# A change to a kernel

A Trainium2 kernel in raw Bass. Each change is traced through the code before it is run; then its result is given, and at the end why.

## The inputs

The reference program's inputs, by name, type and shape:

~~~text
x: float32 [64, 64, 128]
ctx_1024: float32 [64, 64, 128]
g_xattn: float32 [1]
g_ffn: float32 [1]
L0_xattn_ln1_g: float32 [128]
L0_xattn_ln1_b: float32 [128]
L0_xattn_ln2_g: float32 [128]
L0_xattn_ln2_b: float32 [128]
L0_xattn_Wq: float32 [128, 128]
L0_xattn_Wk: float32 [128, 128]
L0_xattn_Wv: float32 [128, 128]
L0_xattn_Wfc: float32 [128, 128]
L0_ffn_Wg: float32 [128, 8]
L0_ffn_Ws1: float32 [128, 256]
L0_ffn_Ws3: float32 [128, 256]
L0_ffn_Ws2: float32 [256, 128]
L0_ffn_We1: float32 [8, 128, 256]
L0_ffn_We3: float32 [8, 128, 256]
L0_ffn_We2: float32 [8, 256, 128]
~~~

## The kernel

This version passes the check below. Parts that the changes do not touch are left out, as marked.

~~~python
from contextlib import ExitStack
import concourse.bass as bass
from concourse import mybir
ALU = mybir.AluOpType
ACT = mybir.ActivationFunctionType
AX_X = mybir.AxisListType.X
F32 = mybir.dt.float32
F32R = mybir.dt.float32r
P = 128
EPS = 1e-5
def gated_attention_and_experts(nc, x, ctx_in, g_xattn, g_ffn, ln1_g, ln1_b, ln2_g, ln2_b,
                                wq, wk, wv, wfc, wg, ws1, ws3, ws2, we1, we3, we2, out):
    B, L, D = x.shape
    E, _, F = we1.shape
    HEADS = 16
    HD = D // HEADS
    SCALE = float(HD) ** -0.5
    NT = B * L // P
    HG = HEADS // 2
    CG = HG * HD
    NE = E + 1
    FH = F // P
    CH = 4
    NC = NT // CH
    CT = CH * P
    UP = 2 * F
    WUP = NE * UP
    WALL = WUP + NE * FH * D
    WSL = WALL // NT
    VW = 2 * HD + 2
    NHP = HEADS // 2
# ... lines 32 to 35 left out
    with ExitStack() as stack:
        def sb(name, shape, dt=F32):
            return stack.enter_context(nc.sbuf_tensor(name, shape, dt))
        def sem(name):
            return stack.enter_context(nc.semaphore(name))
        x_sb = sb("x_sb", [P, NT, D])
        c_sb = sb("c_sb", [P, NT, D])
        w_raw = sb("w_raw", [P, WALL])
        w_hi = sb("w_hi", [P, WALL], F32R)
        w_lo = sb("w_lo", [P, WALL], F32R)
        xT_hi = sb("xT_hi", [P, NC, CT], F32R)
        xT_lo = sb("xT_lo", [P, NC, CT], F32R)
# ... lines 48 to 50 left out
        wfc_sb = sb("wfc_sb", [P, D])
# ... lines 52 to 58 left out
        ident = sb("ident", [P, P])
# ... lines 60 to 62 left out
        mv = sb("mv", [P, 2, 2, 2])
        var_eps = sb("var_eps", [P, 2])
        var_x = sb("var_x", [P, 1])
        var_x_eps = sb("var_x_eps", [P, 1])
        rstd_x = sb("rstd_x", [P, 1])
        scale_in = sb("scale_in", [P, 2, 2])
        var2_eps = sb("var2_eps", [P, 1])
        minus_half = sb("minus_half", [P, 2])
        eps = sb("eps", [P, 2])
        norm = sb("norm", [P, 2, 2, D])
# ... lines 73 to 76 left out
        q_blk = sb("q_blk", [P, 2, 2, P])
        v_mov = sb("v_mov", [P, 2, NHP, 2, VW])
        row_max = sb("row_max", [P, 2, HEADS])
        prob = sb("prob", [P, 2, HEADS, L])
        probT = sb("probT", [P, 2, NHP, P])
        inv_sum = sb("inv_sum", [P, NHP, 2])
        attn = sb("attn", [P, 2, D])
        attnT = sb("attnT", [P, 2, D])
        stats2 = sb("stats2", [P, 6])
        mv2 = sb("mv2", [P, 2, 2])
        rs2 = sb("rs2", [P, 2])
        xn2 = sb("xn2", [P, 2, D])
        gt = sb("gt", [P, NT, E])
        gt2 = sb("gt2", [P, NT, E])
        pick1 = sb("pick1", [P, NT, E])
        pick2 = sb("pick2", [P, NT, E])
        key = sb("key", [P, NT, E])
# ... lines 94 to 101 left out
        h_hi = sb("h_hi", [P, 2, FH, CT], F32R)
        h_lo = sb("h_lo", [P, 2, FH, CT], F32R)
        ps = stack.enter_context(nc.psum_tensor("ps", [P, 8, 512], F32))
        p_in = ps[:, 0, 0:2 * D].rearrange("p (a d) -> p a d", a=2)
        p_kq = ps[:, 1, 0:4 * L].rearrange("p (a l) -> p a l", a=4)
        p_v = ps[:, 1, 256:256 + 2 * CG].rearrange("p (a h d) -> p a h d", a=2, d=HD)
        p_s = ps[:, 2:4, :].rearrange("p g (h k) -> p (g h) k", k=L)
        p_pT = ps[:, 4:6, :]
        p_o = ps[:, 6, 0:NHP * 2 * VW].rearrange("p (h b v) -> p h b v", h=NHP, b=2)
        p_out = ps[:, 7, 0:D]
# ... lines 112 to 115 left out
        w_all_in = sem("w_all_in")
# ... lines 117 to 121 left out
        v_static = sem("v_static")
# ... lines 123 to 125 left out
        aggr_done = sem("aggr_done")
        scale_step = sem("scale_step")
        scale_ready = sem("scale_ready")
        var2_done = sem("var2_done")
        norm_ready = sem("norm_ready")
        norm_turned = sem("norm_turned")
        sT_ready = sem("sT_ready")
        kqv_ready = sem("kqv_ready")
        k_out = sem("k_out")
        kqv_out = sem("kqv_out")
        k_masked = sem("k_masked")
        s_ready = sem("s_ready")
        max_done = sem("max_done")
        s_shifted = sem("s_shifted")
        exp_done = sem("exp_done")
        prob_turned = sem("prob_turned")
        probT_a = sem("probT_a")
        probT_b = sem("probT_b")
        o_ready = sem("o_ready")
        inv_done = sem("inv_done")
        attn_ready = sem("attn_ready")
        attn_turned = sem("attn_turned")
        attnT_ready = sem("attnT_ready")
        fc_ready = sem("fc_ready")
        x2_ready = sem("x2_ready")
        stats2_done = sem("stats2_done")
        aggr2_done = sem("aggr2_done")
        rs2_done = sem("rs2_done")
        xn2_ready = sem("xn2_ready")
        xn2_turned = sem("xn2_turned")
        xT_hi_ready = sem("xT_hi_ready")
        xT_lo_ready = sem("xT_lo_ready")
        w_hi_ready = sem("w_hi_ready")
        w_split = sem("w_split")
# ... lines 160 to 173 left out
        FIRST, LAST = -3, NT + 3
        LOOP_FROM = 4
        LOOP_TO = LOOP_FROM + 2 * ((NT - 3 - LOOP_FROM) // 2)
        def attention_steps(eng, step):
            for t in range(FIRST, LOOP_FROM):
                step(t, t % 2)
            with eng.Fori(0, (LOOP_TO - LOOP_FROM) // 2) as j:
                for u in range(2):
                    step(j * 2 + (LOOP_FROM + u), (LOOP_FROM + u) % 2)
            for t in range(LOOP_TO, LAST + 1):
                step(t, t % 2)
        def within(i):
            return not isinstance(i, int) or 0 <= i < NT
        def reused(i, n=2):
            return not isinstance(i, int) or i >= n
        UNITS = 2 * NE
        def expert_units(eng, first, unit):
            first()
            with eng.Fori(0, NC // 2 - 1) as j:
                for n in range(UNITS):
                    unit(j, n, True)
            for n in range(UNITS):
                unit(NC // 2 - 1, n, n < UNITS - 1)
        def chunk_of(j, n):
            return j * 2 + n // NE
        def w_up(w, e, which, f):
            at = e * UP + which * F + f * P
            return w[:, at:at + P]
        def w_down(w, e, f):
            at = WUP + (e * FH + f) * D
            return w[:, at:at + D]
        def xT_tile(t, i):
            flat = t[:, :, :].rearrange("p c t -> p (c t)")
            return flat[:, i * P:(i + 1) * P] if isinstance(i, int) else flat[:, bass.ts(i, P)]
        @block.sync
        def _(sp):
            q = NT // 4
            sp.dma_start(c_sb[:, 0:q, :], ct[:, 0:q, :]).then_inc(c_in[0], 16)
            sp.dma_start(x_sb[:, 0:q, :], xt[:, 0:q, :]).then_inc(x_in[0], 16)
            for k in range(1, 4):
                sp.dma_start(c_sb[:, k * q:(k + 1) * q, :], ct[:, k * q:(k + 1) * q, :]).then_inc(c_in[k], 16)
                sp.dma_start(x_sb[:, k * q:(k + 1) * q, :], xt[:, k * q:(k + 1) * q, :]).then_inc(x_in[k], 16)
            up = w_raw[:, 0:WUP].rearrange("p (e w f) -> p e w f", e=NE, w=2)
            down = w_raw[:, WUP:WALL].rearrange("p (e d) -> p e d", e=NE * FH)
            sp.dma_start(up[:, 0:E, 0, :], we1.rearrange("e d f -> d e f")).then_inc(w_all_in, 16)
            sp.dma_start(up[:, 0:E, 1, :], we3.rearrange("e d f -> d e f")).then_inc(w_all_in, 16)
            sp.dma_start(up[:, E, 0, :], ws1).then_inc(w_all_in, 16)
            sp.dma_start(up[:, E, 1, :], ws3).then_inc(w_all_in, 16)
            sp.dma_start(down[:, 0:E * FH, :], we2.rearrange("e (h f) d -> f (e h) d", f=P)).then_inc(w_all_in, 16)
            sp.dma_start(down[:, E * FH:NE * FH, :], ws2.rearrange("(h f) d -> f h d", f=P)).then_inc(w_all_in, 16)
            with sp.Fori(0, NC) as c:
                sp.wait_ge(acc_done, (c + 1) * (NE * CH))
                sp.dma_start(ot[:, bass.ts(c, CH), :], x_sb[:, bass.ts(c, CH), :]).then_inc(out_done, 16)
            sp.wait_ge(out_done, 16 * NC)
        @block.gpsimd
        def _(pool):
# ... lines 230 to 249 left out
            SC = 6
            def step(t, b):
                i = t + 3
                m = 1 - b
                if within(i):
                    pool.wait_ge(aggr_done, i + 1)
                    if reused(i):
                        pool.wait_ge(norm_ready, i - 1)
                    at = i * SC + 1
                    pool.tensor_tensor(var_eps[:, :], mv[:, m, :, 1], eps[:, :], ALU.add).then_inc(scale_step, 1)
                    pool.wait_ge(scale_step, at + 1)
                    pool.tensor_tensor(scale_in[:, m, :], var_eps[:, :], minus_half[:, :],
                                       ALU.pow).then_inc(scale_step, 1)
                    pool.wait_ge(scale_step, at + 2)
                    one = scale_in[:, m, 1:2]
                    pool.tensor_tensor(var_x[:, :], mv[:, m, 1, 1:2], one, ALU.mult).then_inc(scale_step, 1)
                    pool.wait_ge(scale_step, at + 3)
                    pool.tensor_tensor(var_x[:, :], var_x[:, :], one, ALU.mult).then_inc(scale_step, 1)
                    pool.wait_ge(scale_step, at + 4)
                    pool.tensor_tensor(var_x_eps[:, :], var_x[:, :], eps[:, 0:1], ALU.add).then_inc(scale_step, 1)
                    pool.wait_ge(scale_step, at + 5)
                    pool.tensor_tensor(rstd_x[:, :], var_x_eps[:, :], minus_half[:, 0:1],
                                       ALU.pow).then_inc(scale_step, 1)
                    pool.wait_ge(scale_step, at + 6)
                    pool.tensor_tensor(one, rstd_x[:, :], one, ALU.mult).then_inc(scale_ready, 1)
                    pool.wait_ge(scale_ready, i + 1)
                i = t - 2
                if within(i):
                    pool.wait_ge(aggr2_done, i + 1)
                    pool.tensor_tensor(var2_eps[:, :], mv2[:, b, 1:2], eps[:, 0:1], ALU.add).then_inc(var2_done, 1)
                    pool.wait_ge(var2_done, i + 1)
                    if reused(i):
                        pool.wait_ge(xn2_ready, i - 1)
                    pool.tensor_tensor(rs2[:, b:b + 1], var2_eps[:, :], minus_half[:, 0:1],
                                       ALU.pow).then_inc(rs2_done, 1)
                    pool.wait_ge(rs2_done, i + 1)
                i = t + 1
                if within(i):
                    pool.wait_ge(k_out, i + 1)
                    if reused(i):
                        pool.wait_ge(s_ready, i - 1)
                    shape = [P, 2, HG, L]
                    pool.tensor_tensor(k_mask[:, m, :, :, :],
                                       k_st[:, m, :, :].unsqueeze(2).broadcast_to(shape),
                                       head_mask[:, :].unsqueeze(1).unsqueeze(3).broadcast_to(shape),
                                       ALU.mult).then_inc(k_masked, 1)
                if within(t):
                    if isinstance(t, int) and t == 0:
                        pool.wait_ge(w_all_in, 96)
                    s = slice(t * WSL, (t + 1) * WSL) if isinstance(t, int) else bass.ts(t, WSL)
                    pool.tensor_copy(w_hi[:, s], w_raw[:, s]).then_inc(w_hi_ready, 1)
                    pool.wait_ge(w_hi_ready, t + 1)
                    pool.tensor_tensor(w_lo[:, s], w_raw[:, s], w_hi[:, s].bitcast(F32),
                                       ALU.subtract).then_inc(w_split, 1)
            attention_steps(pool, step)
            def low(j, n, f):
                u = j * UNITS + n
                m = n % 2
                pool.wait_ge(h_hi_done, u * FH + f + 1)
                pool.tensor_tensor(h_lo[:, m, f, :], h[:, f, :], h_hi[:, m, f, :].bitcast(F32),
                                   ALU.subtract).then_inc(h_lo_done, 1)
            def unit(j, n, more):
                if more:
                    for f in range(FH):
                        low(j, n + 1, f)
            expert_units(pool, lambda: [low(0, 0, f) for f in range(FH)], unit)
        @block.scalar
        def _(act):
# ... lines 318 to 326 left out
            def step(t, b):
                i = t - 2
                if within(i):
                    act.wait_ge(attn_turned, i + 1)
                    if reused(i):
                        act.wait_ge(fc_ready, i - 1)
                    act.activation(attnT[:, b, :], p_out, ACT.Copy).then_inc(attnT_ready, 1)
                i = t + 1
                m = 1 - b
                if within(i):
                    act.wait_ge(norm_turned, i + 1)
                    if reused(i):
                        act.wait_ge(kqv_ready, i - 1)
                    act.activation(sT[:, m, :], p_in[:, 0, :], ACT.Identity, bias=ln_sb[:, 1:2], scale=ln_sb[:, 0:1])
                    act.activation(tT[:, m, :], p_in[:, 1, :], ACT.Identity, bias=ln_sb[:, 3:4],
                                   scale=ln_sb[:, 2:3]).then_inc(sT_ready, 1)
                i = t - 1
                if within(i):
                    act.wait_ge(prob_turned, i + 1)
                    if reused(i):
                        act.wait_ge(o_ready, i - 1)
                    act.activation(probT[:, m, 0:NHP // 2, :].rearrange("p h q -> p (h q)"), p_pT[:, 0, :],
                                   ACT.Copy).then_inc(probT_a, 1)
                i = t + 1
                if within(i):
                    act.wait_ge(kqv_ready, i + 1)
                    if reused(i):
                        act.wait_ge(k_masked, i - 1)
                        act.wait_ge(s_ready, i - 1)
                        act.wait_ge(o_ready, i - 1)
                    act.activation(k_st[:, m, :, :], p_kq[:, 0:2, :], ACT.Copy).then_inc(k_out, 1)
                    if isinstance(i, int) and i == 0:
                        act.wait_ge(v_static, 1)
                    for s in range(2):
                        r = slice(L * s, L * s + L)
                        act.activation(q_blk[r, m, :, r], p_kq[r, 2:4, :], ACT.Copy)
                    for s in range(2):
                        r = slice(L * s, L * s + L)
                        last = act.activation(v_mov[r, m, :, :, HD * s:HD * s + HD],
                                              p_v[r, :, :, :].rearrange("p a h d -> p h a d"), ACT.Copy)
                    last.then_inc(kqv_out, 1)
                if within(t):
                    act.wait_ge(s_shifted, t + 1)
                    act.activation(prob[:, b, :, :], prob[:, b, :, :], ACT.Exp, scale=SCALE).then_inc(exp_done, 1)
                i = t - 4
                if within(i):
                    act.wait_ge(xn2_turned, i + 1)
                    act.activation(xT_tile(xT_hi, i), p_out, ACT.Copy).then_inc(xT_hi_ready, 1)
# ... lines 375 to 392 left out
            def unit(j, n, more):
                if more:
                    hidden(j, n + 1)
            expert_units(act, lambda: hidden(0, 0), unit)
        @block.vector
        def _(dve):
# ... lines 399 to 403 left out
            def step(t, b):
                m = 1 - b
                i = t + 3
                if within(i):
                    if reused(i, 1):
                        dve.wait_ge(aggr_done, i)
                    if reused(i):
                        dve.wait_ge(norm_ready, i - 1)
                i = t - 2
                if within(i):
                    if reused(i, 1):
                        dve.wait_ge(aggr2_done, i)
                    if reused(i):
                        dve.wait_ge(xn2_ready, i - 1)
                if within(t):
                    dve.wait_ge(s_ready, t + 1)
                    if reused(t):
                        dve.wait_ge(prob_turned, t - 1)
                    dve.tensor_reduce(row_max[:, b, :], p_s, AX_X, ALU.max).then_inc(max_done, 1)
                    dve.wait_ge(max_done, t + 1)
                    dve.tensor_tensor(prob[:, b, :, :], p_s,
                                      row_max[:, b, :].unsqueeze(2).broadcast_to([P, HEADS, L]),
                                      ALU.subtract).then_inc(s_shifted, 1)
                i = t - 1
                if within(i):
                    dve.wait_ge(prob_turned, i + 1)
                    if reused(i):
                        dve.wait_ge(o_ready, i - 1)
                    dve.tensor_copy(probT[:, m, NHP // 2:NHP, :].rearrange("p h q -> p (h q)"),
                                    p_pT[:, 1, :]).then_inc(probT_b, 1)
                i = t - 2
                if within(i):
                    dve.wait_ge(fc_ready, i + 1)
                    if isinstance(i, int) and i == 0:
                        dve.wait_ge(gate_ready, 1)
                    dve.scalar_tensor_tensor(out=x_sb[:, i, :], in0=p_out, scalar=gate[:, 0:1], in1=x_sb[:, i, :],
                                             op0=ALU.mult, op1=ALU.add).then_inc(x2_ready, 1)
                    dve.wait_ge(x2_ready, i + 1)
                i = t - 3
                if within(i):
                    dve.wait_ge(rs2_done, i + 1)
                    if reused(i):
                        dve.wait_ge(xn2_turned, i - 1)
                    dve.tensor_scalar(xn2[:, m, :], x_sb[:, i, :], mv2[:, m, 0:1], rs2[:, m:m + 1], ALU.subtract,
                                      ALU.mult).then_inc(xn2_ready, 1)
                i = t - 2
# ... lines 450 to 452 left out
                if within(i):
# ... lines 454 to 460 left out
                    dve.bn_stats(stats[:, 0, :], c_sb[:, i, :])
                    dve.bn_stats(stats[:, 1, :], x_sb[:, i, :]).then_inc(stats_done, 1)
                if within(t - 2):
                    dve.wait_ge(stats2_done, t - 1)
# ... lines 465 to 473 left out
                if within(t - 2):
                    dve.bn_aggr(mv2[:, b, :], stats2[:, :]).then_inc(aggr2_done, 1)
# ... lines 476 to 489 left out
                i = t - 4
                if within(i):
                    dve.wait_ge(xT_hi_ready, i + 1)
                    dve.tensor_tensor(xT_tile(xT_lo, i), p_out, xT_tile(xT_hi, i).bitcast(F32),
                                      ALU.subtract).then_inc(xT_lo_ready, 1)
                i = t + 2
                if within(i):
                    dve.wait_ge(scale_ready, i + 1)
                    if reused(i):
                        dve.wait_ge(norm_turned, i - 1)
                    dve.tensor_scalar(norm[:, b, 0, :], c_sb[:, i, :], mv[:, b, 0, 0:1], scale_in[:, b, 0:1],
                                      ALU.subtract, ALU.mult)
                    dve.tensor_scalar(norm[:, b, 1, :], x_sb[:, i, :], mv[:, b, 1, 0:1], scale_in[:, b, 1:2],
                                      ALU.subtract, ALU.mult).then_inc(norm_ready, 1)
# ... lines 504 to 508 left out
            def then(instruction):
                count[0] += 1
                instruction.then_inc(route, 1)
                dve.wait_ge(route, count[0])
            full = [P, NT, E]
            def spread(v):
                return v[:, :].unsqueeze(2).broadcast_to(full)
# ... lines 516 to 539 left out
            def hidden(j, n):
                u = j * UNITS + n
                first = isinstance(j, int) and j == 0
                for f in range(FH):
                    dve.wait_ge(u_ready, u * FH + f + 1)
                    dve.wait_ge(silu_done, u * FH + f + 1)
                    if not (first and n == 0):
                        dve.wait_ge(h_lo_done, (u - 1) * FH + f + 1)
                    dve.tensor_tensor(h[:, f, :], ps[:, 2 * f + 1, :], sg[:, f, :], ALU.mult).then_inc(h_done, 1)
# ... lines 549 to 564 left out
        def _(pe):
            pe.wait_ge(consts_ready, 1)
            pe.wait_ge(w_in, 64)
            def step(t, b):
                m = 1 - b
                if within(t):
                    pe.wait_ge(kqv_out, t + 1)
# ... lines 572 to 578 left out
                i = t - 2
                if within(i):
                    pe.wait_ge(attn_ready, i + 1)
                    if reused(i, 3):
                        pe.wait_ge(xT_lo_ready, i - 2)
                    pe.transpose(p_out, attn[:, b, :], ident[:, :]).then_inc(attn_turned, 1)
                i = t + 1
                if within(i):
                    pe.wait_ge(norm_ready, i + 1)
                    if reused(i, 1):
                        pe.wait_ge(sT_ready, i)
                    pe.transpose(p_in[:, 0, :], norm[:, m, 0, :], ident[:, :])
                    pe.transpose(p_in[:, 1, :], norm[:, m, 1, :], ident[:, :]).then_inc(norm_turned, 1)
                i = t - 1
                if within(i):
                    pe.wait_ge(exp_done, i + 1)
                    if reused(i, 1):
                        pe.wait_ge(probT_a, i)
                        pe.wait_ge(probT_b, i)
                    flat = prob[:, m, :, :].rearrange("p h k -> p (h k)")
                    for hp in range(NHP):
                        last = pe.transpose(ps[:, 4 + hp // 4, (hp % 4) * P:(hp % 4 + 1) * P],
                                            flat[:, hp * P:(hp + 1) * P], ident[:, :])
                    last.then_inc(prob_turned, 1)
                i = t - 2
                if within(i):
                    pe.wait_ge(attnT_ready, i + 1)
                    pe.matmul(p_out, attnT[:, b, :], wfc_sb[:, :], start=True, stop=True).then_inc(fc_ready, 1)
                i = t + 1
                if within(i):
                    pe.wait_ge(sT_ready, i + 1)
                    if reused(i, 1):
                        pe.wait_ge(kqv_out, i)
# ... lines 612 to 622 left out
                i = t - 1
                if within(i):
                    pe.wait_ge(probT_a, i + 1)
                    pe.wait_ge(probT_b, i + 1)
# ... lines 627 to 632 left out
                i = t - 4
                if within(i):
                    pe.wait_ge(xn2_ready, i + 1)
                    if within(i + 2):
                        pe.wait_ge(x2_ready, i + 3)
                    else:
                        pe.wait_ge(xT_lo_ready, i)
                    pe.transpose(p_out, xn2[:, b, :], ident[:, :]).then_inc(xn2_turned, 1)
# ... lines 641 to 687 left out
_INS = ['x', 'ctx_1024', 'g_xattn', 'g_ffn', 'L0_xattn_ln1_g', 'L0_xattn_ln1_b', 'L0_xattn_ln2_g', 'L0_xattn_ln2_b',
        'L0_xattn_Wq', 'L0_xattn_Wk', 'L0_xattn_Wv', 'L0_xattn_Wfc', 'L0_ffn_Wg', 'L0_ffn_Ws1', 'L0_ffn_Ws3',
        'L0_ffn_Ws2', 'L0_ffn_We1', 'L0_ffn_We3', 'L0_ffn_We2']
_OUTS = [((64, 64, 128), 'float32')]
def kernel(**inputs):
# ... lines 693 to 698 left out
    for name in _INS:
        a = _np.ascontiguousarray(inputs[name])
        arrays[f"in_{name}_dram"] = a
        args.append(nc.dram_tensor(f"in_{name}_dram", a.shape, _mybir.dt.from_np(a.dtype), kind="ExternalInput").ap())
    for i, (shape, dtype) in enumerate(_OUTS):
        dt = _mybir.dt.from_np(_np.dtype(dtype))
        args.append(nc.dram_tensor(f"out_{i}_dram", shape, dt, kind="ExternalOutput").ap())
# ... lines 706 to 710 left out
~~~

## The check

Each version is built for the chip and then run in the instruction-level simulator with its race detector on. The run must end, and the outputs must be finite and agree with the reference within bounds. A version can fail by a data race, a semaphore race, a deadlock, NaN or inf, wrong values, a read of memory that it has not written, or a refusal by the build. The simulator fills memory that was never written with NaN and refuses most reads of bytes that still belong to an earlier tile.

## Change 1, to the kernel above

~~~diff
--- before.py
+++ after.py
@@ -63,10 +63,9 @@
         mv = sb("mv", [P, 2, 2, 2])
         var_eps = sb("var_eps", [P, 2])
         var_x = sb("var_x", [P, 1])
-        var_x_eps = sb("var_x_eps", [P, 1])
-        rstd_x = sb("rstd_x", [P, 1])
+        var_b_eps = sb("var_b_eps", [P, 2])
+        rstd_b = sb("rstd_b", [P, 2])
         scale_in = sb("scale_in", [P, 2, 2])
-        var2_eps = sb("var2_eps", [P, 1])
         minus_half = sb("minus_half", [P, 2])
         eps = sb("eps", [P, 2])
         norm = sb("norm", [P, 2, 2, D])
@@ -85,12 +84,8 @@
         stats2 = sb("stats2", [P, 6])
         mv2 = sb("mv2", [P, 2, 2])
         rs2 = sb("rs2", [P, 2])
+        xT_f32 = sb("xT_f32", [P, 2, D])
         xn2 = sb("xn2", [P, 2, D])
-        gt = sb("gt", [P, NT, E])
-        gt2 = sb("gt2", [P, NT, E])
-        pick1 = sb("pick1", [P, NT, E])
-        pick2 = sb("pick2", [P, NT, E])
-        key = sb("key", [P, NT, E])
         order = sb("order", [P, E])
         top1 = sb("top1", [P, NT])
         top2 = sb("top2", [P, NT])
@@ -99,10 +94,13 @@
         wgt = sb("wgt", [P, NT, NE])
         sg = c_sb[:, 0:FH * CH, :].rearrange("p (f c) d -> p f (c d)", f=FH)
         h = c_sb[:, FH * CH:2 * FH * CH, :].rearrange("p (f c) d -> p f (c d)", f=FH)
+        gt, gt2, pick1, pick2, key = (
+            c_sb[:, k:k + 2, :].rearrange("p a (t e) -> p (a t) e", e=E) for k in range(2 * FH * CH, 2 * FH * CH + 10, 2))
         h_hi = sb("h_hi", [P, 2, FH, CT], F32R)
         h_lo = sb("h_lo", [P, 2, FH, CT], F32R)
         ps = stack.enter_context(nc.psum_tensor("ps", [P, 8, 512], F32))
         p_in = ps[:, 0, 0:2 * D].rearrange("p (a d) -> p a d", a=2)
+        p_x2 = ps[:, 0, 2 * D:3 * D]
         p_kq = ps[:, 1, 0:4 * L].rearrange("p (a l) -> p a l", a=4)
         p_v = ps[:, 1, 256:256 + 2 * CG].rearrange("p (a h d) -> p a h d", a=2, d=HD)
         p_s = ps[:, 2:4, :].rearrange("p g (h k) -> p (g h) k", k=L)
@@ -127,6 +125,7 @@
         scale_step = sem("scale_step")
         scale_ready = sem("scale_ready")
         var2_done = sem("var2_done")
+        tail_step = sem("tail_step")
         norm_ready = sem("norm_ready")
         norm_turned = sem("norm_turned")
         sT_ready = sem("sT_ready")
@@ -139,8 +138,7 @@
         s_shifted = sem("s_shifted")
         exp_done = sem("exp_done")
         prob_turned = sem("prob_turned")
-        probT_a = sem("probT_a")
-        probT_b = sem("probT_b")
+        probT_done = sem("probT_done")
         o_ready = sem("o_ready")
         inv_done = sem("inv_done")
         attn_ready = sem("attn_ready")
@@ -150,6 +148,7 @@
         x2_ready = sem("x2_ready")
         stats2_done = sem("stats2_done")
         aggr2_done = sem("aggr2_done")
+        xT_f32_ready = sem("xT_f32_ready")
         rs2_done = sem("rs2_done")
         xn2_ready = sem("xn2_ready")
         xn2_turned = sem("xn2_turned")
@@ -171,8 +170,8 @@
         y_ready = sem("y_ready")
         acc_done = sem("acc_done")
         block = stack.enter_context(nc.Block())
-        FIRST, LAST = -3, NT + 3
-        LOOP_FROM = 4
+        FIRST, LAST = -3, NT + 4
+        LOOP_FROM = 5
         LOOP_TO = LOOP_FROM + 2 * ((NT - 3 - LOOP_FROM) // 2)
         def attention_steps(eng, step):
             for t in range(FIRST, LOOP_FROM):
@@ -205,6 +204,8 @@
         def xT_tile(t, i):
             flat = t[:, :, :].rearrange("p c t -> p (c t)")
             return flat[:, i * P:(i + 1) * P] if isinstance(i, int) else flat[:, bass.ts(i, P)]
+        def w_slice(t):
+            return slice(t * WSL, (t + 1) * WSL) if isinstance(t, int) else bass.ts(t, WSL)
         @block.sync
         def _(sp):
             q = NT // 4
@@ -249,40 +250,51 @@
             pool.wait_ge(scale_step, 1)
             SC = 6
             def step(t, b):
-                i = t + 3
                 m = 1 - b
+                i = t + 2
+                i2 = t - 4
                 if within(i):
                     pool.wait_ge(aggr_done, i + 1)
                     if reused(i):
                         pool.wait_ge(norm_ready, i - 1)
                     at = i * SC + 1
-                    pool.tensor_tensor(var_eps[:, :], mv[:, m, :, 1], eps[:, :], ALU.add).then_inc(scale_step, 1)
+                    one = scale_in[:, b, 1:2]
+                    pool.tensor_tensor(var_eps[:, :], mv[:, b, :, 1], eps[:, :], ALU.add).then_inc(scale_step, 1)
                     pool.wait_ge(scale_step, at + 1)
-                    pool.tensor_tensor(scale_in[:, m, :], var_eps[:, :], minus_half[:, :],
+                    pool.tensor_tensor(scale_in[:, b, :], var_eps[:, :], minus_half[:, :],
                                        ALU.pow).then_inc(scale_step, 1)
                     pool.wait_ge(scale_step, at + 2)
-                    one = scale_in[:, m, 1:2]
-                    pool.tensor_tensor(var_x[:, :], mv[:, m, 1, 1:2], one, ALU.mult).then_inc(scale_step, 1)
+                    pool.tensor_tensor(var_x[:, :], mv[:, b, 1, 1:2], one, ALU.mult).then_inc(scale_step, 1)
                     pool.wait_ge(scale_step, at + 3)
                     pool.tensor_tensor(var_x[:, :], var_x[:, :], one, ALU.mult).then_inc(scale_step, 1)
                     pool.wait_ge(scale_step, at + 4)
-                    pool.tensor_tensor(var_x_eps[:, :], var_x[:, :], eps[:, 0:1], ALU.add).then_inc(scale_step, 1)
+                    pool.tensor_tensor(var_b_eps[:, 0:1], var_x[:, :], eps[:, 0:1], ALU.add).then_inc(scale_step, 1)
+                if within(i2):
+                    pool.wait_ge(aggr2_done, i2 + 1)
+                    pool.tensor_tensor(var_b_eps[:, 1:2], mv2[:, b, 1:2], eps[:, 0:1], ALU.add).then_inc(var2_done, 1)
+                    pool.wait_ge(var2_done, i2 + 1)
+                if within(i):
                     pool.wait_ge(scale_step, at + 5)
-                    pool.tensor_tensor(rstd_x[:, :], var_x_eps[:, :], minus_half[:, 0:1],
+                    cols = slice(0, 2 if within(i2) else 1)
+                    pool.tensor_tensor(rstd_b[:, cols], var_b_eps[:, cols], minus_half[:, cols],
                                        ALU.pow).then_inc(scale_step, 1)
                     pool.wait_ge(scale_step, at + 6)
-                    pool.tensor_tensor(one, rstd_x[:, :], one, ALU.mult).then_inc(scale_ready, 1)
+                    pool.tensor_tensor(one, rstd_b[:, 0:1], one, ALU.mult).then_inc(scale_ready, 1)
                     pool.wait_ge(scale_ready, i + 1)
-                i = t - 2
-                if within(i):
-                    pool.wait_ge(aggr2_done, i + 1)
-                    pool.tensor_tensor(var2_eps[:, :], mv2[:, b, 1:2], eps[:, 0:1], ALU.add).then_inc(var2_done, 1)
-                    pool.wait_ge(var2_done, i + 1)
-                    if reused(i):
-                        pool.wait_ge(xn2_ready, i - 1)
-                    pool.tensor_tensor(rs2[:, b:b + 1], var2_eps[:, :], minus_half[:, 0:1],
-                                       ALU.pow).then_inc(rs2_done, 1)
-                    pool.wait_ge(rs2_done, i + 1)
+                elif within(i2):
+                    pool.tensor_tensor(rstd_b[:, 1:2], var_b_eps[:, 1:2], minus_half[:, 1:2],
+                                       ALU.pow).then_inc(tail_step, 1)
+                    pool.wait_ge(tail_step, i2 - (NT - 6) + 1)
+                if within(i2):
+                    if reused(i2):
+                        pool.wait_ge(xn2_ready, i2 - 1)
+                    pool.tensor_copy(rs2[:, b:b + 1], rstd_b[:, 1:2]).then_inc(rs2_done, 1)
+                    pool.wait_ge(rs2_done, i2 + 1)
+                if within(t):
+                    pool.wait_ge(w_hi_ready, t + 1)
+                    s = w_slice(t)
+                    pool.tensor_tensor(w_lo[:, s], w_raw[:, s], w_hi[:, s].bitcast(F32),
+                                       ALU.subtract).then_inc(w_split, 1)
                 i = t + 1
                 if within(i):
                     pool.wait_ge(k_out, i + 1)
@@ -293,14 +305,11 @@
                                        k_st[:, m, :, :].unsqueeze(2).broadcast_to(shape),
                                        head_mask[:, :].unsqueeze(1).unsqueeze(3).broadcast_to(shape),
                                        ALU.mult).then_inc(k_masked, 1)
-                if within(t):
-                    if isinstance(t, int) and t == 0:
-                        pool.wait_ge(w_all_in, 96)
-                    s = slice(t * WSL, (t + 1) * WSL) if isinstance(t, int) else bass.ts(t, WSL)
-                    pool.tensor_copy(w_hi[:, s], w_raw[:, s]).then_inc(w_hi_ready, 1)
-                    pool.wait_ge(w_hi_ready, t + 1)
-                    pool.tensor_tensor(w_lo[:, s], w_raw[:, s], w_hi[:, s].bitcast(F32),
-                                       ALU.subtract).then_inc(w_split, 1)
+                i = t - 5
+                if within(i):
+                    pool.wait_ge(xT_f32_ready, i + 1)
+                    pool.tensor_tensor(xT_tile(xT_lo, i), xT_f32[:, m, :], xT_tile(xT_hi, i).bitcast(F32),
+                                       ALU.subtract).then_inc(xT_lo_ready, 1)
             attention_steps(pool, step)
             def low(j, n, f):
                 u = j * UNITS + n
@@ -325,14 +334,12 @@
             act.wait_ge(small_in, 16 * 7)
             act.activation(gate[:, :], gate_raw[:, :], ACT.Tanh).then_inc(gate_ready, 1)
             def step(t, b):
-                i = t - 2
-                if within(i):
-                    act.wait_ge(attn_turned, i + 1)
-                    if reused(i):
-                        act.wait_ge(fc_ready, i - 1)
-                    act.activation(attnT[:, b, :], p_out, ACT.Copy).then_inc(attnT_ready, 1)
+                m = 1 - b
+                i = t - 1
+                if within(i):
+                    act.wait_ge(s_shifted, i + 1)
+                    act.activation(prob[:, m, :, :], prob[:, m, :, :], ACT.Exp, scale=SCALE).then_inc(exp_done, 1)
                 i = t + 1
-                m = 1 - b
                 if within(i):
                     act.wait_ge(norm_turned, i + 1)
                     if reused(i):
@@ -340,13 +347,12 @@
                     act.activation(sT[:, m, :], p_in[:, 0, :], ACT.Identity, bias=ln_sb[:, 1:2], scale=ln_sb[:, 0:1])
                     act.activation(tT[:, m, :], p_in[:, 1, :], ACT.Identity, bias=ln_sb[:, 3:4],
                                    scale=ln_sb[:, 2:3]).then_inc(sT_ready, 1)
-                i = t - 1
-                if within(i):
-                    act.wait_ge(prob_turned, i + 1)
-                    if reused(i):
-                        act.wait_ge(o_ready, i - 1)
-                    act.activation(probT[:, m, 0:NHP // 2, :].rearrange("p h q -> p (h q)"), p_pT[:, 0, :],
-                                   ACT.Copy).then_inc(probT_a, 1)
+                i = t - 2
+                if within(i):
+                    act.wait_ge(attn_turned, i + 1)
+                    if reused(i):
+                        act.wait_ge(fc_ready, i - 1)
+                    act.activation(attnT[:, b, :], p_out, ACT.Copy).then_inc(attnT_ready, 1)
                 i = t + 1
                 if within(i):
                     act.wait_ge(kqv_ready, i + 1)
@@ -356,7 +362,7 @@
                         act.wait_ge(o_ready, i - 1)
                     act.activation(k_st[:, m, :, :], p_kq[:, 0:2, :], ACT.Copy).then_inc(k_out, 1)
                     if isinstance(i, int) and i == 0:
-                        act.wait_ge(v_static, 1)
+                        act.wait_ge(v_static, 2)
                     for s in range(2):
                         r = slice(L * s, L * s + L)
                         act.activation(q_blk[r, m, :, r], p_kq[r, 2:4, :], ACT.Copy)
@@ -365,13 +371,26 @@
                         last = act.activation(v_mov[r, m, :, :, HD * s:HD * s + HD],
                                               p_v[r, :, :, :].rearrange("p a h d -> p h a d"), ACT.Copy)
                     last.then_inc(kqv_out, 1)
+                i = t - 1
+                if within(i):
+                    for half in range(2):
+                        act.wait_ge(prob_turned, i * 2 + half + 1)
+                        if reused(i) and half == 0:
+                            act.wait_ge(o_ready, i - 1)
+                        act.activation(probT[:, m, half * NHP // 2:(half + 1) * NHP // 2, :].rearrange("p h q -> p (h q)"),
+                                       p_pT[:, half, :], ACT.Copy).then_inc(probT_done, 1)
+                i = t - 5
+                if within(i):
+                    act.wait_ge(xn2_turned, i + 1)
+                    act.activation(xT_tile(xT_hi, i), p_x2, ACT.Copy)
+                    if reused(i):
+                        act.wait_ge(xT_lo_ready, i - 1)
+                    act.activation(xT_f32[:, m, :], p_x2, ACT.Copy).then_inc(xT_f32_ready, 1)
                 if within(t):
-                    act.wait_ge(s_shifted, t + 1)
-                    act.activation(prob[:, b, :, :], prob[:, b, :, :], ACT.Exp, scale=SCALE).then_inc(exp_done, 1)
-                i = t - 4
-                if within(i):
-                    act.wait_ge(xn2_turned, i + 1)
-                    act.activation(xT_tile(xT_hi, i), p_out, ACT.Copy).then_inc(xT_hi_ready, 1)
+                    if isinstance(t, int) and t == 0:
+                        act.wait_ge(w_all_in, 96)
+                    s = w_slice(t)
+                    act.activation(w_hi[:, s], w_raw[:, s], ACT.Copy).then_inc(w_hi_ready, 1)
             attention_steps(act, step)
             act.wait_ge(logits_ready, 1)
             act.activation(gt[:, :, :], ps[:, 6, 0:NT * E].rearrange("p (t e) -> p t e", e=E), ACT.Exp,
@@ -403,50 +422,33 @@
             dve.memset(v_mov[L:P, :, :, :, 2 * HD + 1:2 * HD + 2], 1.0).then_inc(v_static, 1)
             def step(t, b):
                 m = 1 - b
-                i = t + 3
-                if within(i):
-                    if reused(i, 1):
-                        dve.wait_ge(aggr_done, i)
-                    if reused(i):
-                        dve.wait_ge(norm_ready, i - 1)
-                i = t - 2
+                if within(t + 3):
+                    if reused(t + 3, 1):
+                        dve.wait_ge(aggr_done, t + 3)
+                    if reused(t + 3):
+                        dve.wait_ge(norm_ready, t + 2)
+                i = t - 3
                 if within(i):
                     if reused(i, 1):
                         dve.wait_ge(aggr2_done, i)
-                    if reused(i):
-                        dve.wait_ge(xn2_ready, i - 1)
-                if within(t):
-                    dve.wait_ge(s_ready, t + 1)
-                    if reused(t):
-                        dve.wait_ge(prob_turned, t - 1)
-                    dve.tensor_reduce(row_max[:, b, :], p_s, AX_X, ALU.max).then_inc(max_done, 1)
-                    dve.wait_ge(max_done, t + 1)
-                    dve.tensor_tensor(prob[:, b, :, :], p_s,
-                                      row_max[:, b, :].unsqueeze(2).broadcast_to([P, HEADS, L]),
-                                      ALU.subtract).then_inc(s_shifted, 1)
-                i = t - 1
-                if within(i):
-                    dve.wait_ge(prob_turned, i + 1)
-                    if reused(i):
-                        dve.wait_ge(o_ready, i - 1)
-                    dve.tensor_copy(probT[:, m, NHP // 2:NHP, :].rearrange("p h q -> p (h q)"),
-                                    p_pT[:, 1, :]).then_inc(probT_b, 1)
-                i = t - 2
-                if within(i):
                     dve.wait_ge(fc_ready, i + 1)
                     if isinstance(i, int) and i == 0:
                         dve.wait_ge(gate_ready, 1)
                     dve.scalar_tensor_tensor(out=x_sb[:, i, :], in0=p_out, scalar=gate[:, 0:1], in1=x_sb[:, i, :],
                                              op0=ALU.mult, op1=ALU.add).then_inc(x2_ready, 1)
+                if within(t):
+                    dve.wait_ge(s_ready, t + 1)
+                    if reused(t):
+                        dve.wait_ge(prob_turned, (t - 1) * 2)
+                    dve.tensor_reduce(row_max[:, b, :], p_s, AX_X, ALU.max).then_inc(max_done, 1)
+                    dve.wait_ge(max_done, t + 1)
+                    if within(i):
+                        dve.wait_ge(x2_ready, i + 1)
+                    dve.tensor_tensor(prob[:, b, :, :], p_s,
+                                      row_max[:, b, :].unsqueeze(2).broadcast_to([P, HEADS, L]),
+                                      ALU.subtract).then_inc(s_shifted, 1)
+                elif within(i):
                     dve.wait_ge(x2_ready, i + 1)
-                i = t - 3
-                if within(i):
-                    dve.wait_ge(rs2_done, i + 1)
-                    if reused(i):
-                        dve.wait_ge(xn2_turned, i - 1)
-                    dve.tensor_scalar(xn2[:, m, :], x_sb[:, i, :], mv2[:, m, 0:1], rs2[:, m:m + 1], ALU.subtract,
-                                      ALU.mult).then_inc(xn2_ready, 1)
-                i = t - 2
                 if within(i):
                     dve.bn_stats(stats2[:, :], x_sb[:, i, :]).then_inc(stats2_done, 1)
                 i = t + 3
@@ -460,8 +462,26 @@
                             dve.wait_ge(x_in[k], 16)
                     dve.bn_stats(stats[:, 0, :], c_sb[:, i, :])
                     dve.bn_stats(stats[:, 1, :], x_sb[:, i, :]).then_inc(stats_done, 1)
-                if within(t - 2):
-                    dve.wait_ge(stats2_done, t - 1)
+                i = t + 2
+                if within(i):
+                    dve.wait_ge(scale_ready, i + 1)
+                    if reused(i):
+                        dve.wait_ge(norm_turned, i - 1)
+                    dve.tensor_scalar(norm[:, b, 0, :], c_sb[:, i, :], mv[:, b, 0, 0:1], scale_in[:, b, 0:1],
+                                      ALU.subtract, ALU.mult)
+                    dve.tensor_scalar(norm[:, b, 1, :], x_sb[:, i, :], mv[:, b, 1, 0:1], scale_in[:, b, 1:2],
+                                      ALU.subtract, ALU.mult).then_inc(norm_ready, 1)
+                i = t - 4
+                if within(i):
+                    dve.wait_ge(rs2_done, i + 1)
+                    if reused(i):
+                        dve.wait_ge(xn2_turned, i - 1)
+                    dve.tensor_scalar(xn2[:, b, :], x_sb[:, i, :], mv2[:, b, 0:1], rs2[:, b:b + 1], ALU.subtract,
+                                      ALU.mult).then_inc(xn2_ready, 1)
+                if within(t - 3):
+                    dve.wait_ge(stats2_done, t - 2)
+                    if reused(t - 3):
+                        dve.wait_ge(xn2_ready, t - 4)
                 if within(t + 3):
                     dve.wait_ge(stats_done, t + 4)
                 i = t - 1
@@ -471,8 +491,8 @@
                         r = slice(L * s, L * s + L)
                         last = dve.reciprocal(inv_sum[r, :, :], p_o[r, :, s, 2 * HD:VW])
                     last.then_inc(inv_done, 1)
-                if within(t - 2):
-                    dve.bn_aggr(mv2[:, b, :], stats2[:, :]).then_inc(aggr2_done, 1)
+                if within(t - 3):
+                    dve.bn_aggr(mv2[:, m, :], stats2[:, :]).then_inc(aggr2_done, 1)
                 if within(t + 3):
                     dve.bn_aggr(mv[:, m, 0, :], stats[:, 0, :])
                     dve.bn_aggr(mv[:, m, 1, :], stats[:, 1, :]).then_inc(aggr_done, 1)
@@ -487,20 +507,6 @@
                             p_o[r, :, s, 0:2 * HD].rearrange("p h (s d) -> p h s d", s=2),
                             inv_sum[r, :, :].unsqueeze(3).broadcast_to([L, NHP, 2, HD]), ALU.mult)
                     last.then_inc(attn_ready, 1)
-                i = t - 4
-                if within(i):
-                    dve.wait_ge(xT_hi_ready, i + 1)
-                    dve.tensor_tensor(xT_tile(xT_lo, i), p_out, xT_tile(xT_hi, i).bitcast(F32),
-                                      ALU.subtract).then_inc(xT_lo_ready, 1)
-                i = t + 2
-                if within(i):
-                    dve.wait_ge(scale_ready, i + 1)
-                    if reused(i):
-                        dve.wait_ge(norm_turned, i - 1)
-                    dve.tensor_scalar(norm[:, b, 0, :], c_sb[:, i, :], mv[:, b, 0, 0:1], scale_in[:, b, 0:1],
-                                      ALU.subtract, ALU.mult)
-                    dve.tensor_scalar(norm[:, b, 1, :], x_sb[:, i, :], mv[:, b, 1, 0:1], scale_in[:, b, 1:2],
-                                      ALU.subtract, ALU.mult).then_inc(norm_ready, 1)
             attention_steps(dve, step)
             dve.tensor_copy(wg_hi[:, :], wg_raw[:, :]).then_inc(wg_hi_ready, 1)
             dve.wait_ge(wg_hi_ready, 1)
@@ -567,6 +573,15 @@
             pe.wait_ge(w_in, 64)
             def step(t, b):
                 m = 1 - b
+                i = t + 1
+                if within(i):
+                    pe.wait_ge(norm_ready, i + 1)
+                    if reused(i, 1):
+                        pe.wait_ge(sT_ready, i)
+                    if within(t - 6):
+                        pe.wait_ge(xT_f32_ready, t - 5)
+                    pe.transpose(p_in[:, 0, :], norm[:, m, 0, :], ident[:, :])
+                    pe.transpose(p_in[:, 1, :], norm[:, m, 1, :], ident[:, :]).then_inc(norm_turned, 1)
                 if within(t):
                     pe.wait_ge(kqv_out, t + 1)
                     pe.wait_ge(k_masked, t + 1)
@@ -576,34 +591,6 @@
                         last = pe.matmul(ps[:, 2 + g, :], q_blk[:, b, g, :],
                                          k_mask[:, b, g, :, :].rearrange("p h k -> p (h k)"), start=True, stop=True)
                     last.then_inc(s_ready, 1)
-                i = t - 2
-                if within(i):
-                    pe.wait_ge(attn_ready, i + 1)
-                    if reused(i, 3):
-                        pe.wait_ge(xT_lo_ready, i - 2)
-                    pe.transpose(p_out, attn[:, b, :], ident[:, :]).then_inc(attn_turned, 1)
-                i = t + 1
-                if within(i):
-                    pe.wait_ge(norm_ready, i + 1)
-                    if reused(i, 1):
-                        pe.wait_ge(sT_ready, i)
-                    pe.transpose(p_in[:, 0, :], norm[:, m, 0, :], ident[:, :])
-                    pe.transpose(p_in[:, 1, :], norm[:, m, 1, :], ident[:, :]).then_inc(norm_turned, 1)
-                i = t - 1
-                if within(i):
-                    pe.wait_ge(exp_done, i + 1)
-                    if reused(i, 1):
-                        pe.wait_ge(probT_a, i)
-                        pe.wait_ge(probT_b, i)
-                    flat = prob[:, m, :, :].rearrange("p h k -> p (h k)")
-                    for hp in range(NHP):
-                        last = pe.transpose(ps[:, 4 + hp // 4, (hp % 4) * P:(hp % 4 + 1) * P],
-                                            flat[:, hp * P:(hp + 1) * P], ident[:, :])
-                    last.then_inc(prob_turned, 1)
-                i = t - 2
-                if within(i):
-                    pe.wait_ge(attnT_ready, i + 1)
-                    pe.matmul(p_out, attnT[:, b, :], wfc_sb[:, :], start=True, stop=True).then_inc(fc_ready, 1)
                 i = t + 1
                 if within(i):
                     pe.wait_ge(sT_ready, i + 1)
@@ -620,24 +607,42 @@
                                              wv_sb[:, :].rearrange("p (h o d) -> p o h d", o=2, d=HD)[:, o, :, :],
                                              start=True, stop=True)
                     last.then_inc(kqv_ready, 1)
+                i = t - 2
+                if within(i):
+                    pe.wait_ge(attn_ready, i + 1)
+                    if reused(i, 1):
+                        pe.wait_ge(x2_ready, i)
+                    pe.transpose(p_out, attn[:, b, :], ident[:, :]).then_inc(attn_turned, 1)
                 i = t - 1
                 if within(i):
-                    pe.wait_ge(probT_a, i + 1)
-                    pe.wait_ge(probT_b, i + 1)
+                    pe.wait_ge(exp_done, i + 1)
+                    flat = prob[:, m, :, :].rearrange("p h k -> p (h k)")
+                    for half in range(2):
+                        if reused(i, 1):
+                            pe.wait_ge(probT_done, i * 2 - 1 + half)
+                        for hp in range(half * NHP // 2, (half + 1) * NHP // 2):
+                            last = pe.transpose(ps[:, 4 + half, (hp % 4) * P:(hp % 4 + 1) * P],
+                                                flat[:, hp * P:(hp + 1) * P], ident[:, :])
+                        last.then_inc(prob_turned, 1)
+                i = t - 2
+                if within(i):
+                    pe.wait_ge(attnT_ready, i + 1)
+                    pe.matmul(p_out, attnT[:, b, :], wfc_sb[:, :], start=True, stop=True).then_inc(fc_ready, 1)
+                i = t - 5
+                if within(i):
+                    pe.wait_ge(xn2_ready, i + 1)
+                    if not within(t + 1) and reused(i, 1):
+                        pe.wait_ge(xT_f32_ready, i)
+                    pe.transpose(p_x2, xn2[:, m, :], ident[:, :]).then_inc(xn2_turned, 1)
+                i = t - 1
+                if within(i):
+                    pe.wait_ge(probT_done, i * 2 + 2)
                     if reused(i, 1):
                         pe.wait_ge(attn_ready, i)
                     for hp in range(NHP):
                         last = pe.matmul(p_o[:, hp, :, :].rearrange("p b v -> p (b v)"), probT[:, m, hp, :],
                                          v_mov[:, m, hp, :, :].rearrange("p b v -> p (b v)"), start=True, stop=True)
                     last.then_inc(o_ready, 1)
-                i = t - 4
-                if within(i):
-                    pe.wait_ge(xn2_ready, i + 1)
-                    if within(i + 2):
-                        pe.wait_ge(x2_ready, i + 3)
-                    else:
-                        pe.wait_ge(xT_lo_ready, i)
-                    pe.transpose(p_out, xn2[:, b, :], ident[:, :]).then_inc(xn2_turned, 1)
             attention_steps(pe, step)
             pe.wait_ge(xT_lo_ready, NT)
             pe.wait_ge(wg_split, 1)
~~~

### Trace

1. The hunks, in order:
 - SBUF names: `var_x_eps`, `rstd_x`, `var2_eps` give way to `var_b_eps`, `rstd_b`. `xT_f32` [P,2,D] is new. `gt, gt2, pick1, pick2, key` become views of `c_sb`.
 - PSUM: `p_x2` = bank 0, columns 256 to 383.
 - Semaphores: `tail_step`, `probT_done`, `xT_f32_ready` are new; `probT_a/b` go.
 - Range: `LAST` = NT+4, `LOOP_FROM` = 5.
 - Pool: scale work moves to t+2, second norm to t-4 with a shared pow; `w_hi` copy leaves; `xT_lo` arrives.
 - Scalar: Exp moves to t-1 at the head; probT (both halves) moves behind the kqv copies; `v_static` threshold 1 to 2; `xT_hi`, `xT_f32`, `w_hi` copies at the tail.
 - Vector: x2 at t-3, xn2 at t-4, probT copy and `xT_lo` leave, norm moves earlier.
 - Tensor: p_in transposes first, s, kqv, attn transpose, prob transposes by half, fc, x2 transpose into `p_x2`, o last.

2. Sizes. The output (64, 64, 128) gives B·L = 4096 and NT = 32. The view `c_sb[:, k:k+2, :]` holds 256 elements per partition, which is NT·E for E = 8. With FH = 2 the views take rows 16 to 25 of 32, beside `sg` (0 to 7) and `h` (8 to 15). SBUF use falls by about 4 KiB. These views are first filled after `logits_ready`; the last norm read of `c_sb` precedes the transposes that feed the logits. Closed.

3. Loop range. LOOP_TO = 5 + 2·((32-3-5)//2) = 29, so the loop covers t = 5 to 28. The largest lead t+3 reaches 31, and the longest lag t-5 starts at 0. Inside the loop `reused(i)` is always true, so at t = 5 Scalar's `act.wait_ge(xT_lo_ready, i - 1)` asks for -1. The Trainium skill does not say how such a threshold compares; it stays open.

4. Pool counts. Each tile increments `scale_step` six times, matching SC = 6. At t = -2, i = 0 and `cols` is 0:1, so the unwritten column 1 is not read. At t = 4, i2 = 0 and column 1 has just been written. At t = 30, i = 32 is outside, and the `elif` waits `26 - 26 + 1` = 1; at t = 35 it waits for 6. All operands are SBUF. Slots agree: t+2 and t-4 use b, and Vector's aggregate at t-3 writes `mv2[:, m]`, read one step later as b. Closed.

5. Bank 0 now has two uses. May TensorE write p_in while Scalar reads `p_x2`? At step t, TensorE waits `xT_f32_ready, t - 5` before its p_in transposes, so tile t-6 has been copied. May it write `p_x2` while Scalar reads p_in? The kqv matmuls earlier in that step follow `pe.wait_ge(sT_ready, i + 1)` with i = t+1. From t = 31 the `xT_f32_ready, i` wait covers the missing case. The PSUM page's rule that two engines must not meet in one bank and quadrant is kept.

6. `v_static`. One increment is printed, on the Vector memset of `v_mov[L:P, ...]`. Setup lines before it are left out, as is Pool's setup, so whether a second increment exists cannot be read.

7. `probT_done` and `prob_turned` counts. Tile i raises each by two. TensorE's half 0 waits 2i-1 and half 1 waits 2i, the two halves of tile i-1. Scalar waits `i * 2 + half + 1`. Vector's `(t - 1) * 2` covers tile t-2, the previous owner of its `prob` slot. The counts are right. What remains is the place of these instructions in each queue.

8. Scalar queue at step t, new order: Exp(t-1); sT(t+1); attnT(t-2); kqv copies (t+1); probT(t-1); xT(t-5); w_hi(t). The kqv block keeps, under `if reused(i)` with i = t+1, the context line `act.wait_ge(o_ready, i - 1)`. Since `o_ready` rises by one per tile, a threshold of t means that tiles 0 to t-1 have finished their o matmuls. That guards the `v_mov` slot of tile t-1.

9. Who produces o of tile t-1? TensorE at step t, in its last block: `i = t - 1`, `pe.wait_ge(probT_done, i * 2 + 2)`, then the matmuls with `last.then_inc(o_ready, 1)`. That threshold is 2t. Only Scalar's probT block increments `probT_done`, and for tile t-1 that block belongs to step t, behind the kqv copies. Does anything else raise either semaphore? The printed increments are only those, and no hunk adds another.

10. By hand. Steps t = -3 to 0:
 - t = -1: i = t+1 = 0, `reused(0)` is false, so the kqv copies pass if `v_static` does.
 - t = 0: i = 1, also not reused. The probT index is -1, so nothing is written. Scalar then copies w_hi(0), which frees Pool's w_lo(0) and then k_mask(1).
 - t = 1: Exp(0) follows `s_shifted` 1 from Vector's step 0. sT(2) follows TensorE's p_in transposes for tile 2. attnT's index is -1, skipped. Then i = 2: TensorE's kqv(2) comes before its prob work and can finish. `k_masked` ≥ 1 and `s_ready` ≥ 1 are met. `o_ready` ≥ 1 is not.

11. TensorE at t = 1: s(1), kqv(2), no attn transpose, prob transposes of tile 0 in two halves after `exp_done` 1, no fc, no x2 transpose, then `probT_done` ≥ 2 for o(0). Scalar would supply those two increments in its step 1 probT block, but it stands at `o_ready` ≥ 1 before that block. TensorE stands at `probT_done` ≥ 2 before the increment of `o_ready`.

12. Could Scalar's probT run ahead of the stalled instruction? The PSUM page says that the ScalarE queue is strict FIFO, and TensorE moves only weight loads ahead, with matmuls in program order. So the cycle cannot open. In the kernel before the change, probT(t-1) halves were copied before the kqv block, by Scalar and by Vector, so the same `o_ready` wait could be met. Moving both halves behind it closes the circle, on every schedule.

13. Remaining places. Vector's step 1 stops at its inverse for tile 0, which needs o(0), so `attn(0)` never appears. Pool's step 1 waits for `w_hi_ready` 2, which lies after the stuck block. All engines end up waiting. The threshold in step 3 lies at t = 5 and is never reached. The open item in step 6 can only stop the run earlier, in the same way.

14. Weighing. Names, counts, slots and bank 0 hold as printed. The certain fault is the pair `act.wait_ge(o_ready, i - 1)` before probT(t-1) and `pe.wait_ge(probT_done, i * 2 + 2)` before the `o_ready` increment, first met at t = 1 and independent of timing. The forecast is that the run will stop there with Scalar and TensorE waiting on each other.

Verdict before the run: it deadlocks (chance of passing: 3 in 100).

### Result

The version deadlocked.

~~~text
DeadlockException: Deadlock detected!
simulate(): machine quiescent with 53 timeline(s) still parked — deadlock:
  core 0 I-1804: parked on SemWait { wait: SyncWait { sync_type: semaphore, id: 138, ant_name: Some("o_ready"), wait_mode: sem_ge_imm, wait_value: Some(1), wait_reg: None }, receive_overhead_ns: 7 }
  core 0 I-187: parked on SemWait { wait: SyncWait { sync_type: semaphore, id: 153, ant_name: Some("w_hi_ready"), wait_mode: sem_ge_imm, wait_value: Some(2), wait_reg: None }, receive_overhead_ns: 35 }
  core 0 I-3482: parked on SemWait { wait: SyncWait { sync_type: semaphore, id: 137, ant_name: Some("probT_done"), wait_mode: sem_ge_imm, wait_value: Some(2), wait_reg: None }, receive_overhead_ns: 29 }
[cut]
~~~

## Why change 1 failed

Another version passed the same check. Against the failing version (the hunks that bear on the fault; 6 others are left out):

~~~diff
--- before.py
+++ after.py
@@ -131,7 +130,8 @@
         sT_ready = sem("sT_ready")
         kqv_ready = sem("kqv_ready")
         k_out = sem("k_out")
-        kqv_out = sem("kqv_out")
+        q_out = sem("q_out")
+        v_out = sem("v_out")
         k_masked = sem("k_masked")
         s_ready = sem("s_ready")
         max_done = sem("max_done")
@@ -359,18 +357,13 @@
                     if reused(i):
                         act.wait_ge(k_masked, i - 1)
                         act.wait_ge(s_ready, i - 1)
-                        act.wait_ge(o_ready, i - 1)
                     act.activation(k_st[:, m, :, :], p_kq[:, 0:2, :], ACT.Copy).then_inc(k_out, 1)
                     if isinstance(i, int) and i == 0:
-                        act.wait_ge(v_static, 2)
+                        act.wait_ge(v_static, 1)
                     for s in range(2):
                         r = slice(L * s, L * s + L)
-                        act.activation(q_blk[r, m, :, r], p_kq[r, 2:4, :], ACT.Copy)
-                    for s in range(2):
-                        r = slice(L * s, L * s + L)
-                        last = act.activation(v_mov[r, m, :, :, HD * s:HD * s + HD],
-                                              p_v[r, :, :, :].rearrange("p a h d -> p h a d"), ACT.Copy)
-                    last.then_inc(kqv_out, 1)
+                        last = act.activation(q_blk[r, m, :, r], p_kq[r, 2:4, :], ACT.Copy)
+                    last.then_inc(q_out, 1)
                 i = t - 1
                 if within(i):
                     for half in range(2):
@@ -386,6 +379,17 @@
                     if reused(i):
                         act.wait_ge(xT_lo_ready, i - 1)
                     act.activation(xT_f32[:, m, :], p_x2, ACT.Copy).then_inc(xT_f32_ready, 1)
+                i = t + 1
+                if within(i):
+                    if isinstance(i, int) and i == 0:
+                        act.wait_ge(v_static, 2)
+                    if reused(i):
+                        act.wait_ge(o_ready, i - 1)
+                    for s in range(2):
+                        r = slice(L * s, L * s + L)
+                        last = act.activation(v_mov[r, m, :, :, HD * s:HD * s + HD],
+                                              p_v[r, :, :, :].rearrange("p a h d -> p h a d"), ACT.Copy)
+                    last.then_inc(v_out, 1)
                 if within(t):
                     if isinstance(t, int) and t == 0:
                         act.wait_ge(w_all_in, 96)
@@ -583,7 +590,7 @@
                     pe.transpose(p_in[:, 0, :], norm[:, m, 0, :], ident[:, :])
                     pe.transpose(p_in[:, 1, :], norm[:, m, 1, :], ident[:, :]).then_inc(norm_turned, 1)
                 if within(t):
-                    pe.wait_ge(kqv_out, t + 1)
+                    pe.wait_ge(q_out, t + 1)
                     pe.wait_ge(k_masked, t + 1)
                     if reused(t, 1):
                         pe.wait_ge(s_shifted, t)
@@ -595,7 +602,7 @@
                 if within(i):
                     pe.wait_ge(sT_ready, i + 1)
                     if reused(i, 1):
-                        pe.wait_ge(kqv_out, i)
+                        pe.wait_ge(v_out, i)
                     for which, w, src in ((0, wk_sb, sT), (1, wq_sb, tT)):
                         for g in range(2):
                             for s in range(2):
@@ -636,6 +643,7 @@
                     pe.transpose(p_x2, xn2[:, m, :], ident[:, :]).then_inc(xn2_turned, 1)
                 i = t - 1
                 if within(i):
+                    pe.wait_ge(v_out, i + 1)
                     pe.wait_ge(probT_done, i * 2 + 2)
                     if reused(i, 1):
                         pe.wait_ge(attn_ready, i)
~~~

The message parks I-1804 on `o_ready` ≥ 1, I-3482 on `probT_done` ≥ 2 and I-187 on `w_hi_ready` ≥ 2. It names no engine, but each value fits one printed wait at t = 1.

- Scalar, i = 2: `act.wait_ge(o_ready, i - 1)` asks for 1. Behind it in program order stand the tile 0 copies with `.then_inc(probT_done, 1)`, then `w_hi`.
- TensorE, i = 0: `pe.wait_ge(probT_done, i * 2 + 2)` asks for 2, before the matmuls that end in `last.then_inc(o_ready, 1)`.
- Pool: `pool.wait_ge(w_hi_ready, t + 1)` asks for 2, a follower of the stuck Scalar queue.

The deciding rule comes from the code and the message: each increment lies behind the other engine's wait. The PSUM page adds that the ScalarE queue is strict FIFO.

The `o_ready` wait also stands in the original kernel. There Scalar's half of the probT copies precedes it, and Vector copies the other half in its own queue.

The repair splits `kqv_out` into `q_out` and `v_out`. The `o_ready` wait and the `v_mov` copies move behind probT, while k and q stay early. TensorE then waits `v_out` before reusing the V bank and before o. The slot guard survives, and moving it behind probT cures the cycle. A chip would hang too, since the same in-order waits could never be met; not run.

The trace in hindsight. The forecast was right. Steps 8 to 12 decided it: threshold i - 1 = 1 for i = 2, against 0·2 + 2 = 2 for tile 0. Both values are in the message, and step 13's `w_hi_ready` 2 is there as well.



The result settles step 6: Scalar got past `v_static` ≥ 2 to reach t = 1, so the second increment exists in left-out lines. Step 3's threshold of -1 at t = 5 was not run. Whether the passing version still meets that threshold lies in hunks that are not printed.

Step 13's stop of Vector rests on a left-out wait before `dve.reciprocal`, and the message, which is cut and names no engine, does not settle it: a Vector wait for o(0) would also read `o_ready` ≥ 1. Step 2's FH = 2 follows from `FH = F // P` with F = 256 and P = 128.

To carry over. When a change reorders blocks within one engine's step, check for each wait now ahead of a moved block whether the semaphore it awaits is raised only after another engine has received that block's increment; run the first trip where the `reused` guard turns true.
